# A change to a kernel

A Trainium2 kernel in raw Bass. Each change is traced through the code before it is run; then its result is given, and at the end why.

## The inputs

From the reference program:

~~~python
kernel_name = 'mk_perceiver_d2_seqx_r8_da69f1'
~~~

The reference program's inputs, by name, type and shape:

~~~text
x: float32 [2, 128, 128]
ctx_1024: float32 [2, 2048, 128]
mask_Bx1xSxS2_ff0: float32 [2, 1, 128, 2048]
L0_xattn_wq: float32 [128, 16, 8]
L0_xattn_wk: float32 [128, 16, 8]
L0_xattn_wv: float32 [128, 16, 8]
L0_xattn_wo: float32 [16, 8, 128]
L0_attn_W_dq: float32 [64, 128]
L0_attn_W_uq: float32 [128, 64]
L0_attn_W_dkv: float32 [64, 128]
L0_attn_W_uk: float32 [128, 64]
L0_attn_W_uv: float32 [128, 64]
L0_attn_W_o: float32 [128, 128]
L0_ffn_W: float32 [8, 128, 128]
L0_ffn_b: float32 [8, 128]
L0_ffn_logits: float32 [8]
L0_ffn_u: float32 [8]
L1_xattn_Wq: float32 [128, 128]
L1_xattn_Wk: float32 [128, 128]
L1_xattn_Wv: float32 [128, 128]
L1_xattn_Wo: float32 [128, 128]
L1_xattn_bo: float32 [128]
L1_attn_attn_w: float32 [384, 128]
L1_attn_attn_b: float32 [384]
L1_attn_out_w: float32 [128, 128]
L1_attn_out_b: float32 [128]
L1_ffn_router_weight: float32 [16, 128]
L1_ffn_e_bias: float32 [16]
L1_ffn_gate_w: float32 [16, 64, 128]
L1_ffn_up_w: float32 [16, 64, 128]
L1_ffn_down_w: float32 [16, 128, 64]
L1_ffn_sh_gate_w: float32 [128, 128]
L1_ffn_sh_up_w: float32 [128, 128]
L1_ffn_sh_down_w: float32 [128, 128]
~~~

## The kernel

This version passes the check below. Parts that the changes do not touch are left out, as marked.

~~~python
from contextlib import ExitStack
import numpy as np
import concourse.bass as bass
from concourse import mybir
F32 = mybir.dt.float32
BF16 = mybir.dt.bfloat16
U16 = mybir.dt.uint16
U32 = mybir.dt.uint32
I32 = mybir.dt.int32
ALU = mybir.AluOpType
ACT = mybir.ActivationFunctionType
AX = mybir.AxisListType
P = 128
B = 2
H = 16
HD = P // H
SK = 2048
NP = H // 2
NN = NP * B
KB = SK // P
PARTS = 3
SLOTS = [(0, 0), (0, 1), (0, 2), (1, 0), (1, 1), (2, 0)]
K_TIMES = [sum(kp == part for kp, _ in SLOTS) for part in range(PARTS)]
K_LOADS = 2 * PARTS
HR = len(SLOTS) * HD
HOFF = 64
VW = 17
VP = 32
U = 4
E = 16
FB = E * 64 // P
FB1 = FB + 1
GROUPS = 4
SCALE = float(HD) ** -0.5
BIG = 3.0e38
BIGHALF = 2.0e38
EPS = 1e-5
ROUTED_SCALE = 2.5
PK_A = dict(x=0, wq0=256, wk0=384, wv0=512, wo0=640, ident=768)
PK_A_W = 896
PK_B = dict(wk1=0, wv1=128, wq1=256, wo1=384, w_oT=512, w_uv=640, w_uk=704, aq=768, ak=896, av=1024,
            aoT=1152, router=1280, hsel=1296, qsel=1300, sel_o=1304, bq=1322, bk=1323)
PK_B_W = 1324
PK_C = dict(w_dq=0, w_uqT=128, w_dkv=256)
PK_C_W = 384
PK_R = dict(u=0, logits=8, bo1=16, bv=144, bout=272, ebias=400, ones=416)
PK_R_W = 544
PK_M = dict(gate=0, up=1152, down=2304)
PK_M_W = 3456
K1_BANK = (0, 1, 2, 3, 3, 5, 2, 3)
SUB_POOL = ()
C_EXP = 4
C_PV = 16
C_DIV = 2
def perceiver_kernel(nc, packA, packB, packC, packR, packM, ffnW, ffnb, mask, ctxT, selq_d, rep_d, out):
    with ExitStack() as ctx:
        def sb(name, shape, dt=F32):
            return ctx.enter_context(nc.sbuf_tensor(name, shape, dt))
        sems = {}
        def S(name):
            if name not in sems:
                sems[name] = ctx.enter_context(nc.semaphore(name))
            return sems[name]
        bank = ctx.enter_context(nc.psum_tensor("bank", [P, 8, 512], F32))
        kscr = nc.dram_tensor("k_scratch", (2, B, PARTS, H, HD, SK), BF16, kind="Internal").ap()
        wA = sb("wA", [P, PK_A_W])
        wB = sb("wB", [P, PK_B_W])
        wC = sb("wC", [64, PK_C_W])
        wR = sb("wR", [1, PK_R_W])
        wM = sb("wM", [P, PK_M_W])
        ctxT_s = sb("ctxT_s", [P, B * SK])
        mask_s = sb("mask_s", [P, B, SK])
        selq = sb("selq", [P, PARTS * NP * P], BF16)
        rep = sb("rep", [PARTS * E, FB * P], BF16)
        ident_b = sb("ident_b", [P, P], BF16)
        two_ident = sb("two_ident", [P, 2, P])
        kparts = sb("kparts", [P, PARTS, B * SK], BF16)
        k_rest = [sb(f"k_rest{i}", [P, 512]) for i in range(2)]
        v_all = [sb(f"v_all{l}", [P, NP, B, KB, VW]) for l in range(2)]
        kpair = [sb(f"kpair{i}", [P, SK], BF16) for i in range(U)]
        vpair = [sb(f"vpair{i}", [P, KB, VP]) for i in range(2)]
        q_rest = sb("q_rest", [P, B * P])
        q_parts = sb("q_parts", [P, PARTS, B * P], BF16)
        q_max = [sb(f"q_max{i}", [P, 2 * P], BF16) for i in range(2)]
        q_exp = [sb(f"q_exp{i}", [P, 2 * P], BF16) for i in range(2)]
        mx = [sb(f"mx{i}", [P, 2, 2]) for i in range(2)]
        negm = sb("negm", [P, 2])
        m_rows = [sb(f"m_rows{i}", [P, P], BF16) for i in range(2)]
        probs = sb("probs", [P, 4, 512])
        o_sb = [sb(f"o_sb{i}", [P, 2 * P]) for i in range(2)]
        o_rec = sb("o_rec", [P, 2])
        onorm = sb("onorm", [P, B, P])
        oT = sb("oT", [P, B * P])
        x = wA[:, 0:B * P].rearrange("p (b d) -> p b d", b=B)
        st = sb("st", [P, B, 6])
        mv = sb("mv", [P, B, 2])
        ve = sb("ve", [P, B])
        mhalf = sb("mhalf", [P, B])
        y0 = sb("y0", [P, B])
        yt = sb("yt", [P, B])
        rstd = sb("rstd", [P, B])
        xn = sb("xn", [P, B, P])
        xnT = sb("xnT", [P, B * P])
        dead_v = v_all[0][:, :, :, :, :].rearrange("p a b k w -> p (a b k w)")
        kexp = dead_v[:, 0:B * 4 * P].rearrange("p (b j k) -> p b j k", b=B, j=4)
        qexp = dead_v[:, B * 4 * P + B * H * VP:2 * B * 4 * P + B * H * VP].rearrange("p (b g q) -> p b g q", b=B, g=4)
        v32 = dead_v[:, B * 4 * P:B * 4 * P + B * H * VP].rearrange("p (b h w) -> p b h w", b=B, h=H)
        s_sb = sb("s_sb", [P, 2 * 4, 512])
        pT = mask_s[:, :, :].rearrange("p b (w n) -> p (b w) n", n=512)
        o_flat = sb("o_flat", [P, B, 512])
        s_mx = sb("s_mx", [P, 8, 4])
        s_rec = sb("s_rec", [P, B, H])
        att = sb("att", [P, B, P])
        attT = sb("attT", [P, B * P])
        w_g = sb("w_g", [P, P])
        w_gT = sb("w_gT", [P, P])
        k_effT = sb("k_effT", [64, P])
        v_eff = sb("v_eff", [64, P])
        wk_eff = sb("wk_eff", [P, P])
        wv_eff = sb("wv_eff", [P, P])
        gum = sb("gum", [1, 64])
        gidx = sb("gidx", [1, 8], U32)
        wsel = sb("wsel", [P, P])
        bsel = sb("bsel", [P, P])
        biases = sb("biases", [P, 3, P])
        flag_f = sb("flag_f", [P, 2])
        flag_i = sb("flag_i", [1, 1], I32)
        ones_col = sb("ones_col", [P, 1])
        r_e = sb("r_e", [P, B, E])
        r_sc = sb("r_sc", [P, B, E])
        r_scb = sb("r_scb", [P, B, E])
        r_six = sb("r_six", [P, B * GROUPS, 6])
        r_gs = sb("r_gs", [P, B, 8])
        r_v8 = sb("r_v8", [P, B, 8])
        r_top = sb("r_top", [P, B, 8])
        r_top4 = sb("r_top4", [P, B, 8])
        r_mr = sb("r_mr", [P, B, 8])
        r_gm = sb("r_gm", [P, B, 8])
        r_msk = sb("r_msk", [P, B, E])
        r_mr2 = sb("r_mr2", [P, B, E])
        r_sum = sb("r_sum", [P, B])
        comb = sb("comb", [P, B, E])
        comb_rest = sb("comb_rest", [P, B, E])
        comb_parts = sb("comb_parts", [P, B, PARTS, E], BF16)
        combT = sb("combT", [PARTS * E, B * P], BF16)
        f_t = s_sb[:, :, :].rearrange("p w n -> p (w n)")[:, 0:FB1 * 256].rearrange("p (f t) -> p f t", t=256)
        f_h = dead_v[:, 0:FB1 * 256].rearrange("p (f t) -> p f t", t=256)
        f_a = kpair[0][:, :].bitcast(F32)[:, 0:512].rearrange("p (i t) -> p i t", i=2)
        f_c = pT[:, 0:4, :].rearrange("p w (i t) -> p (w i) t", t=256)
        def A_(k, w=P):
            return wA[:, PK_A[k]:PK_A[k] + w]
        def B_(k, w=P):
            return wB[:, PK_B[k]:PK_B[k] + w]
        def C_(k):
            return wC[:, PK_C[k]:PK_C[k] + P]
        def R_(k, w=P):
            return wR[0:1, PK_R[k]:PK_R[k] + w]
        ident = A_("ident")
        ones_row = R_("ones")
        sel_o = B_("sel_o", 18).rearrange("p (a c) -> p a c", a=2)
        WK = [A_("wk0"), B_("wk1")]
        WV = [A_("wv0"), B_("wv1")]
        WQ = [A_("wq0"), B_("wq1")]
        WO = [A_("wo0"), B_("wo1")]
        def r_bank(k):
            return 2 if k % 2 else 7
        def k_bank(l, c):
            return K1_BANK[c] if l else 4 + c % 4
        def v_bank(l, c):
            return 7 - c % 2 if l else 2 + c % 2
        block = ctx.enter_context(nc.Block())
        @block.sync
        def _(sp):
            sp.dma_start(wA[:, :], packA).then_inc(S("in_A"), 16)
            for c in range(4):
                sp.dma_start(ctxT_s[:, c * 1024:(c + 1) * 1024], ctxT[:, c * 1024:(c + 1) * 1024]) \
                    .then_inc(S(f"in_ctx{c}"), 16)
            for b in range(B):
                sp.dma_start(mask_s[:, b, :], mask[b, 0, :, :]).then_inc(S("in_mask"), 16)
            def store_k(l, b):
                for half in range(2):
                    sp.wait_ge(S("k_low"), 8 * l + 4 * b + 2 * half + 2)
                    t = half * SK // 2
                    for kp in range(PARTS):
                        sp.dma_start(kscr[l, b, kp, :, :, t:t + SK // 2],
                                     kparts[:, kp, b * SK + t:b * SK + t + SK // 2]).then_inc(S(f"k_stored{b}"), 16)
            def load_k(l, p, b, u):
                for a in range(2):
                    row = a * HOFF
                    for kp in range(PARTS):
                        times = K_TIMES[kp]
                        src = kscr[l, b, kp, bass.ds(p * 2 + a, 1), :, :].rearrange("h d t -> (h d) t")
                        src = src.unsqueeze(0).to_broadcast([times, HD, SK])
                        sp.dma_start(kpair[u][row:row + times * HD, :], src).then_inc(S(f"k_loaded{u}"), 16)
                        row += times * HD
            def first_k(l, n):
                sp.wait_ge(S(f"k_stored{n % B}"), 16 * 2 * PARTS * (l + 1))
                if l:
                    sp.wait_ge(S("b_done"), 8 * (NN * l + n - 3))
                else:
                    sp.wait_ge(S("k_ones"), U)
                load_k(l, n // B, n % B, n)
            def cross_k(l):
                with sp.Fori(0, 3) as i:
                    for u in range(U):
                        sp.wait_ge(S("b_done"), i * 32 + (8 * (NN * l + u) + 1))
                        load_k(l, i * 2 + (u + 3) // 2, (u + 3) % B, (u + 3) % U)
                sp.wait_ge(S("b_done"), 8 * (NN * l + 12))
                load_k(l, NP - 1, 1, 3)
            store_k(0, 0)
            sp.dma_start(selq[:, :].bitcast(U16), selq_d).then_inc(S("in_selq"), 16)
            store_k(0, 1)
            for n in range(2):
                first_k(0, n)
            sp.dma_start(wB[:, :], packB).then_inc(S("in_B"), 16)
            first_k(0, 2)
            sp.dma_start(biases[:, :, :].rearrange("p k d -> p (k d)"),
                         packR[0:1, PK_R["bo1"]:PK_R["bo1"] + 3 * P].to_broadcast([P, 3 * P])).then_inc(S("in_bias"), 16)
            sp.dma_start(wC[:, :], packC).then_inc(S("in_C"), 16)
            cross_k(0)
            sp.dma_start(wM[:, :], packM).then_inc(S("in_M"), 16)
            sp.dma_start(rep[:, :].bitcast(U16), rep_d).then_inc(S("in_M"), 16)
            sp.wait_ge(S("idx"), 1)
            idx = sp.value_load(gidx[0:1, 0:1], min_val=0, max_val=7)
            sp.dma_start(wsel[:, :], ffnW[bass.ds(idx, 1), :, :]).then_inc(S("in_sel"), 16)
            sp.dma_start(bsel[:, :], ffnb[bass.ds(idx, 1), :].to_broadcast([P, P])).then_inc(S("in_sel"), 16)
            store_k(1, 0)
            for n in (0, 2):
                first_k(1, n)
            store_k(1, 1)
            first_k(1, 1)
            cross_k(1)
            sp.wait_ge(S("y_ready"), 2)
            sp.dma_start(out.rearrange("b t d -> t b d"), x).then_inc(S("out_done"), 16)
            sp.wait_ge(S("out_done"), 16)
        @block.gpsimd
        def _(pool):
            pool.memset(mhalf[:, :], -0.5).then_inc(S("mhalf"), 1)
            two_ones = float(np.array([0x3F80, 0x3F80], np.uint16).view(np.float32)[0])
            for i in range(U):
                pool.memset(kpair[i][:, :].bitcast(F32), two_ones).then_inc(S("k_ones"), 1)
            for i in range(2):
                pool.memset(vpair[i][:, :, :], 0.0).then_inc(S("v_zero"), 1)
            def norm(ph):
                pool.wait_ge(S(f"{ph}_var"), 1)
                pool.tensor_tensor(y0[:, :], ve[:, :], mhalf[:, :], ALU.pow).then_inc(S(f"{ph}_y0"), 1)
            def prep_k(l, c):
                pool.wait_ge(S("k_mid"), 8 * l + c + 1)
                cols = slice(c * 512, (c + 1) * 512)
                pool.tensor_tensor(kparts[:, 2, cols], k_rest[c % 2][:, :], kparts[:, 1, cols], ALU.subtract) \
                    .then_inc(S("k_low"), 1)
            def cross_v(l):
# ... lines 253 to 255 left out
                def one(n, pp, u):
                    pool.wait_ge(S("pv_done"), n * 4 + (C_PV + 4 * NN * l - 4))
                    pool.tensor_copy(vpair[u % 2][:, :, 0:VW], pp).then_inc(S("v_pair"), 1)
                vl = v_all[l][:, :, :, :, :].rearrange("p a b k w -> p (a b k w)")
                with pool.Fori(0, 4) as i:
                    for u in range(U):
                        W = KB * VW
                        src = vl[:, bass.ds(i * (U * W) + u * W, W)].rearrange("p (k w) -> p k w", w=VW)
                        one(i * U + u, src, u)
            def causal(l):
                for w in range(8):
# ... lines 267 to 271 left out
                    if l and w == 2:
# ... lines 273 to 276 left out
                        pool.tensor_tensor(v, v, bias.to_broadcast([P, B, H, HD]), ALU.add).then_inc(S("v_biased"), 1)
                    if w - 1 in SUB_POOL:
                        pool.wait_ge(S("s_max"), 8 * l + w)
                        v = s_sb[:, w - 1, :].rearrange("p (h k) -> p h k", h=4)
# ... lines 281 to 315 left out
        def _(act):
            act.dma_start(wR[:, :], packR).then_inc(S("in_R"), 16)
            chain = [0]
            def link(ins):
                chain[0] += 1
                ins.then_inc(S("act_link"), 1)
                act.wait_ge(S("act_link"), chain[0])
            def copy(dst, src, scale=1.0):
                return act.activation(dst, src, ACT.Copy, scale=scale)
            def prep_k(l, c):
                k = 8 * l + c
                act.wait_ge(S("k_proj"), k + 1)
                if l and c % 4 == 0:
                    act.wait_ge(S(f"k_stored{c // 4}"), 16 * 2 * PARTS)
                copy(kparts[:, 0, c * 512:(c + 1) * 512], bank[:, k_bank(l, c), :]).then_inc(S("k_high"), 1)
            def prep_v(l, c):
                act.wait_ge(S("v_proj"), 8 * l + c + 1)
                b, kb = c // 4, (c % 4) * 4
                copy(v_all[l][:, :, b, kb:kb + 4, 0:16].rearrange("p a k w -> p k a w"),
                     bank[:, v_bank(l, c), :].rearrange("p (k a w) -> p k a w", k=4, a=NP)).then_inc(S("v_copied"), 1)
            def norm(ph):
                act.wait_ge(S(f"{ph}_xnTp"), 1)
                copy(xnT[:, :], bank[:, 0, 0:256]).then_inc(S(f"{ph}_xnT"), 1)
            def query(l):
                act.wait_ge(S("q_proj"), l + 1)
                copy(q_parts[:, 0, :], bank[:, 1, 0:256], SCALE).then_inc(S("q_high"), 1)
            def cross(l):
                g0 = NN * l
                def put_q(dst):
                    copy(dst[0:64, 0:P], bank[0:64, 6, 0:P])
                    return copy(dst[64:P, P:2 * P], bank[64:P, 6, 0:P])
                def put_qm(n, u):
                    act.wait_ge(S("qm_rows"), n + (g0 + 1))
                    put_q(q_max[u % 2]).then_inc(S("qm_put"), 1)
                def put_qe(n, u):
                    act.wait_ge(S("qe_rows"), n + (g0 + 1))
                    put_q(q_exp[u % 2]).then_inc(S("qe_put"), 1)
                def take_o(n, u):
                    act.wait_ge(S("pv_done"), n * 4 + (C_PV + 4 * g0))
                    copy(o_sb[(u + 1) % 2][:, :], bank[:, 7, 0:256]).then_inc(S("o_taken"), 1)
                def exp_unit(n, j):
                    act.wait_ge(S("b_done"), n * 8 + (8 * g0 + j + 1))
                    if j % 2 == 0:
                        act.wait_ge(S("pv_done"), n * 4 + (C_PV + 4 * g0 + j // 2 - 1))
                    act.activation(probs[:, j % 4, :], bank[:, 4 + j % 2, :], ACT.Exp).then_inc(S("exp_done"), 1)
                def body(n, v, qm=True, qe=True):
                    for j in range(8):
                        exp_unit(n, j)
                        if j == 1:
                            if qm:
                                put_qm(n + 2, v + 2)
                            if v:
                                take_o(n, v)
                        if j == 6 and qe:
                            put_qe(n + 1, v + 1)
                        if l == 0 and isinstance(n, int) and (n, j) in k1_after:
                            prep_k(1, k1_after[n, j])
# ... lines 373 to 386 left out
            def self_attention(l):
                def s_copy(w):
                    act.wait_ge(S("s_done"), 8 * l + w + 1)
                    copy(s_sb[:, w, :], bank[:, 4 + w % 4, :]).then_inc(S("s_copied"), 1)
                def s_exp(w):
                    done = sum(k in SUB_POOL for k in range(w + 1))
                    if w in SUB_POOL:
                        act.wait_ge(S("s_sub_pool"), len(SUB_POOL) * l + done)
                    else:
                        act.wait_ge(S("s_sub"), (8 - len(SUB_POOL)) * l + w + 1 - done)
                    act.activation(s_sb[:, w, :], s_sb[:, w, :], ACT.Exp).then_inc(S("s_exp"), 1)
                def p_copy(w):
                    act.wait_ge(S("p_trans"), 8 * l + w + 1)
                    copy(pT[:, w, :], bank[:, w % 2, :]).then_inc(S("p_copied1"), 1)
# ... lines 401 to 460 left out
            def tanh(f):
                act.wait_ge(S("f_done"), f + 1)
                act.activation(f_t[:, f, :], bank[:, 3 + f % 4, 0:256], ACT.Tanh, scale=0.5) \
                    .then_inc(S("f_tanh"), 1)
# ... lines 465 to 475 left out
        def _(dve):
            chain = [0]
            def link(ins):
                chain[0] += 1
                ins.then_inc(S("dve_link"), 1)
                dve.wait_ge(S("dve_link"), chain[0])
            V = nc.vector
# ... lines 483 to 492 left out
            def fold(step):
                dve.wait_ge(S(f"fold{step}"), 1)
                if step == 1:
                    V.tensor_copy(w_g[:, :], bank[:, 4, 0:P])
                    V.tensor_copy(w_gT[:, :], bank[:, 4, P:2 * P])
                    V.tensor_copy(v_eff[:, :], bank[0:64, 4, 2 * P:3 * P]).then_inc(S("fold1_c"), 1)
                elif step == 2:
                    V.tensor_copy(wv_eff[:, :], bank[:, 5, 0:P])
                    V.tensor_copy(k_effT[:, :], bank[0:64, 5, P:2 * P]).then_inc(S("fold2_c"), 1)
                else:
                    V.tensor_copy(wk_eff[:, :], bank[:, 4, 0:P]).then_inc(S("fold3_c"), 1)
# ... lines 504 to 522 left out
            def prep_k(l, c):
                k = 8 * l + c
                cols = slice(c * 512, (c + 1) * 512)
                dve.wait_ge(S("k_high"), k + 1)
                if k >= 2:
                    dve.wait_ge(S("k_low"), k - 1)
                V.tensor_tensor(k_rest[c % 2][:, :], bank[:, k_bank(l, c), :], kparts[:, 0, cols], ALU.subtract) \
                    .then_inc(S("k_rest1"), 1)
                dve.wait_ge(S("k_rest1"), k + 1)
                V.tensor_copy(kparts[:, 1, cols], k_rest[c % 2][:, :]).then_inc(S("k_mid"), 1)
            def query(l):
                dve.wait_ge(S("q_high"), l + 1)
                link(V.scalar_tensor_tensor(q_rest[:, :], bank[:, 1, 0:256], SCALE, q_parts[:, 0, :],
                                            ALU.mult, ALU.subtract))
                link(V.tensor_copy(q_parts[:, 1, :], q_rest[:, :]))
                V.tensor_tensor(q_parts[:, 2, :], q_rest[:, :], q_parts[:, 1, :], ALU.subtract) \
                    .then_inc(S("q_split"), 1)
            def cross(l):
                g0 = NN * l
                def maxima(n, u, w):
                    dve.wait_ge(S("a_done"), n * 4 + (4 * g0 + w + 1))
                    V.tensor_reduce(mx[u % 2][:, w // 2, w % 2:w % 2 + 1],
                                    bank[:, 2 * (w % 2):2 * (w % 2) + 2, :], AX.XY, ALU.max) \
                        .then_inc(S("max_done"), 1)
                def rows(n, u):
                    m3 = m_rows[u % 2][:, :].rearrange("q (a r) -> q a r", a=2)
                    dve.wait_ge(S("max_done"), n * 4 + (4 * g0 + 4))
                    V.tensor_reduce(negm[:, :], mx[u % 2][:, :, :], AX.X, ALU.max, negate=True) \
                        .then_inc(S("neg_done"), 1)
                    dve.wait_ge(S("neg_done"), n + (g0 + 1))
                    V.tensor_copy(m3[:, :, HR], negm[:, :]).then_inc(S("m_high"), 1)
                    dve.wait_ge(S("m_high"), n + (g0 + 1))
                    V.tensor_tensor(m3[:, :, HR + 1], negm[:, :], m3[:, :, HR], ALU.subtract) \
                        .then_inc(S("m_rows"), 1)
                def divide(n, off, b):
                    ps = bank[:, 6, 256:256 + 18].rearrange("p (a c) -> p a c", a=2)
                    dve.wait_ge(S("o_heads"), n + 16 * l)
                    V.reciprocal(o_rec[:, :], ps[:, :, HD]).then_inc(S("o_rec"), 1)
                    dve.wait_ge(S("o_rec"), n + 16 * l)
                    dst = onorm[:, b, bass.ds(off, 16)].rearrange("p (a d) -> p a d", a=2)
                    V.tensor_tensor(dst, ps[:, :, 0:HD], o_rec[:, :].unsqueeze(2).to_broadcast([P, 2, HD]), ALU.mult) \
                        .then_inc(S("o_div"), 1)
# ... lines 565 to 599 left out
            def self_attention(l, within=None):
# ... lines 601 to 612 left out
                def s_max(w):
                    dve.wait_ge(S("s_masked"), 8 * l + w + 1)
                    V.tensor_reduce(s_mx[:, w, :], s_sb[:, w, :].rearrange("p (h k) -> p h k", h=4), AX.X, ALU.max) \
                        .then_inc(S("s_max"), 1)
                def s_sub(w):
                    dve.wait_ge(S("s_max"), 8 * l + w + 1)
                    v = s_sb[:, w, :].rearrange("p (h k) -> p h k", h=4)
                    V.tensor_tensor(v, v, s_mx[:, w, :].unsqueeze(2).to_broadcast([P, 4, P]), ALU.subtract) \
                        .then_inc(S("s_sub"), 1)
                def p_copy(w):
                    dve.wait_ge(S("p_trans"), 8 * l + w + 1)
                    V.tensor_copy(pT[:, w, :], bank[:, w % 2, :]).then_inc(S("p_copied0"), 1)
                for w in range(8 + 4):
                    if w < 8:
                        s_max(w)
                        if w not in SUB_POOL:
                            s_sub(w)
                    if w >= 4 and (w - 4) % 2 == 0:
# ... lines 631 to 651 left out
            def gum_sum():
                dve.wait_ge(S("gum_exp"), 1)
                V.tensor_reduce(gum[:, 32:33], gum[:, 24:32], AX.X, ALU.add).then_inc(S("gum_sum"), 1)
# ... lines 655 to 674 left out
            def add_bias(bias, ready):
                ready()
                link(V.tensor_tensor(x[:, :, :], x[:, :, :], bias.unsqueeze(1).to_broadcast([P, B, P]), ALU.add))
            def n1_before():
                fold(2)
                prep_k(1, 4)
            def n1_after():
                fold(3)
                prep_k(1, 5)
# ... lines 684 to 754 left out
        def _(pe):
            T = nc.tensor
            def mm(out_, lhsT, rhs, start=True, stop=True, **kw):
                return T.matmul(out_, lhsT=lhsT, rhs=rhs, start=start, stop=stop, **kw)
            def prep_k(l, c):
                k = 8 * l + c
                if l == 0:
                    pe.wait_ge(S(f"in_ctx{c // 2}"), 16)
                before = [e for e in range(c) if k_bank(l, e) == k_bank(l, c)]
                if before:
                    pe.wait_ge(S("k_rest1"), 8 * l + before[-1] + 1)
                mm(bank[:, k_bank(l, c), :], WK[l], ctxT_s[:, c * 512:(c + 1) * 512]).then_inc(S("k_proj"), 1)
            def prep_v(l, c):
                k = 8 * l + c
                if c >= 2:
                    pe.wait_ge(S("v_copied"), k - 1)
                for i in range(4):
                    last = mm(bank[:, v_bank(l, c), i * P:(i + 1) * P],
                              ctxT_s[:, c * 512 + i * P:c * 512 + (i + 1) * P], WV[l])
                last.then_inc(S("v_proj"), 1)
            def norm(ph):
                for b in range(B):
                    pe.wait_ge(S(f"{ph}_xn"), b + 1)
                    last = T.transpose(bank[:, 0, b * P:(b + 1) * P], xn[:, b, :], ident)
                last.then_inc(S(f"{ph}_xnTp"), 1)
                pe.wait_ge(S(f"{ph}_xnT"), 1)
            def query(l):
                mm(bank[:, 1, 0:256], WQ[l], xnT[:, :]).then_inc(S("q_proj"), 1)
            def cross(l, masked):
                g0 = NN * l
                def put(p_off, b, done, extra=None):
                    for s in range(PARTS):
                        last = mm(bank[:, 6, 0:P], selq[:, bass.ds(p_off + s * NP * P, P)],
                                  q_parts[:, s, b * P:(b + 1) * P], start=(s == 0),
                                  stop=(s == PARTS - 1 and extra is None))
                    if extra is not None:
                        last = mm(bank[:, 6, 0:P], extra, ident_b[:, :], start=False, stop=True)
                    last.then_inc(S(done), 1)
                def put_max(n, p_off, b):
                    put(p_off, b, "qm_rows")
                def put_exp(n, p_off, u):
                    pe.wait_ge(S("m_rows"), n + (g0 + 1))
                    put(p_off, u % 2, "qe_rows", m_rows[u % 2][:, :])
# ... lines 798 to 811 left out
                def b_unit(n, u, j):
                    if j == 0:
                        pe.wait_ge(S("qe_put"), n + (g0 + 1))
                    pe.wait_ge(S("exp_done"), n * 8 + (C_EXP + 8 * g0 + j - 1))
                    for i in range(2):
                        c = 2 * j + i
                        o = bank[:, 4 + j % 2, i * 256:(i + 1) * 256]
                        last = mm(o, kpair[u % U][:, c * P:(c + 1) * P], q_exp[u % 2][:, :], stop=not masked)
                        if masked:
                            last = mm(o, mask_s[:, u % 2, c * P:(c + 1) * P],
                                      two_ident[:, :, :].rearrange("p a q -> p (a q)"), start=False)
                    last.then_inc(S("b_done"), 1)
                def pv_group(n, u, k):
                    if k == 0:
                        pe.wait_ge(S("v_pair"), n + (g0 + 1))
                        if not (isinstance(n, int) and n + l == 0):
                            pe.wait_ge(S("o_taken"), n + 16 * l)
                    pe.wait_ge(S("exp_done"), n * 8 + (C_EXP + 8 * g0 + 2 * k + 2))
                    for t in range(4):
                        c = 4 * k + t
                        last = mm(bank[t * 32:(t + 1) * 32, 7, 0:256], vpair[u % 2][:, c, :],
                                  probs[:, (c // 2) % 4, (c % 2) * 256:(c % 2 + 1) * 256],
                                  start=(k == 0), stop=(k == KB // 4 - 1))
                    last.then_inc(S("pv_done"), 1)
                def heads(n, u):
                    pe.wait_ge(S("o_taken"), n + 16 * l)
                    pe.wait_ge(S("o_div"), n + (16 * l + C_DIV - 1))
                    for a in range(2):
                        last = mm(bank[:, 6, 256 + 9 * a:256 + 9 * (a + 1)], o_sb[(u + 1) % 2][:, a * P:(a + 1) * P],
                                  sel_o[:, a, :])
                    last.then_inc(S("o_heads"), 1)
                def p_of(i, k):
                    return i * (2 * P) + (k // 2) * P
# ... lines 845 to 923 left out
                def scores(w):
                    b, g = w // 4, w % 4
                    pe.wait_ge(S("qexp"), 2 * l + b + 1)
                    pe.wait_ge(S("kexp"), 2 * l + b + 1)
                    if w >= 4:
                        pe.wait_ge(S("s_copied"), 8 * l + w - 3)
                    mm(bank[:, 4 + w % 4, :], qexp[:, b, g, :],
                       kexp[:, b, :, :].rearrange("p j k -> p (j k)")).then_inc(S("s_done"), 1)
                def transposes(w):
                    pe.wait_ge(S("s_exp"), 8 * l + w + 1)
                    if w >= 2:
                        pe.wait_ge(S(f"p_copied{w % 2}"), 4 * l + w // 2)
                    for h in range(4):
                        last = T.transpose(bank[:, w % 2, h * P:(h + 1) * P], s_sb[:, w, h * P:(h + 1) * P], ident)
                    last.then_inc(S("p_trans"), 1)
                def values(w):
                    b, g = w // 4, w % 4
                    pe.wait_ge(S(f"p_copied{w % 2}"), 4 * l + w // 2 + 1)
                    for t in range(4):
                        last = mm(bank[t * 32:(t + 1) * 32, 2 + b, g * P:(g + 1) * P], v32[:, b, 4 * g + t, :],
                                  pT[:, w, t * P:(t + 1) * P])
                    last.then_inc(S("pv_self"), 1)
                def back(b):
                    pe.wait_ge(S("o_flat"), 2 * l + b + 1)
                    for g in range(4):
                        last = T.transpose(bank[:, 5 + b, g * P:(g + 1) * P], o_flat[:, b, g * P:(g + 1) * P], ident)
                    last.then_inc(S("o_back"), 1)
# ... lines 951 to 1033 left out
            def inner(f):
                if f >= 4:
                    pe.wait_ge(S("f_inner"), f - 3)
                o = bank[:, 3 + f % 4, :]
                for k, c in (("gate", 0), ("up", 256)):
                    w = wM[:, PK_M[k] + f * P:PK_M[k] + (f + 1) * P]
                    last = mm(o[:, c:c + 256], w, xnT[:, :])
                last.then_inc(S("f_done"), 1)
            def weights(k):
                if k >= 2:
                    pe.wait_ge(S("f_weight"), k - 1)
                for i in range(2):
                    last = mm(bank[:, r_bank(k), i * 256:(i + 1) * 256],
                              rep[:, (2 * k + i) * P:(2 * k + i + 1) * P], combT[:, :])
                last.then_inc(S("rep_done"), 1)
            def down(f, first, final):
                pe.wait_ge(S("f_scaled"), f + 1) if f < FB else pe.wait_ge(S("f_inner"), FB1)
                for b in range(B):
                    last = mm(bank[:, b, 0:P], f_h[:, f, b * P:(b + 1) * P],
                              wM[:, PK_M["down"] + f * P:PK_M["down"] + (f + 1) * P], start=first, stop=final)
                return last
# ... lines 1055 to 1072 left out
def v_scratch(t):
    return t[:, :, :].rearrange("p w n -> p (w n)")
# ... lines 1075 to 1097 left out
def kernel(**inp):
# ... lines 1099 to 1126 left out
    for name, a in ins.items():
        a = np.ascontiguousarray(a)
        arrays["in_" + name] = a
        args.append(nc.dram_tensor("in_" + name, a.shape, mybir.dt.from_np(a.dtype), kind="ExternalInput").ap())
    out = nc.dram_tensor("out_0", (B, P, P), F32, kind="ExternalOutput").ap()
# ... lines 1132 to 1135 left out
~~~

## The check

Each version is built for the chip and then run in the instruction-level simulator with its race detector on. The run must end, and the outputs must be finite and agree with the reference within bounds. A version can fail by a data race, a semaphore race, a deadlock, NaN or inf, wrong values, a read of memory that it has not written, or a refusal by the build. The simulator fills memory that was never written with NaN and refuses most reads of bytes that still belong to an earlier tile. The race detector takes semaphore waits and drains, with what follows from them, as order. Queue order serves between TensorE's matmuls and transposes, except in the row-tile case below; on another engine it does not order a compute instruction's write after an earlier compute instruction's read, whatever the distance. It also counts as data races, when nothing orders them, two engines on one PSUM bank and 32-partition quadrant, reads included; two matmuls from different row tiles of one tiling mode into one bank and quadrant; and two Pool instructions in which different Q7 cores both read or both write the same 16 partitions, the cores being counted from each operand's start partition. A wait on an engine's compute instruction covers its earlier compute instructions. Most reads of SBUF or PSUM bytes last written under another tensor's name are refused, padding included.

## Change 1, to the kernel above

~~~diff
--- before.py
+++ after.py
@@ -48,7 +48,7 @@
 PK_M = dict(gate=0, up=1152, down=2304)
 PK_M_W = 3456
 K1_BANK = (0, 1, 2, 3, 3, 5, 2, 3)
-SUB_POOL = ()
+SUB_POOL = (1, 3, 5, 7)
 C_EXP = 4
 C_PV = 16
 C_DIV = 2
~~~

### Trace

1. One hunk, one line: `SUB_POOL` goes from empty to `(1, 3, 5, 7)`. It steers the Pool branch `if w - 1 in SUB_POOL`, the ACT wait in `s_exp`, and the DVE test `if w not in SUB_POOL`. Touched: `s_sb` windows 1, 3, 5, 7, `s_mx`, and semaphores `s_sub`, `s_sub_pool`, `s_max`. No PSUM bank, shape or memory allocation changes.

2. DVE side. The loop runs `for w in range(8 + 4)`, with `s_max(w)` for w below 8 and `s_sub(w)` only for w in {0, 2, 4, 6}. So `s_max` still rises by 8 a layer, and `s_sub` now rises by 4 a layer. The removed `s_sub` calls for odd w take with them their wait `S("s_max"), 8 * l + w + 1`.

3. Do the even windows' waits on ACT still match? `done` counts members up to w. For l=0: w=0 gives 8-4 times 0, plus 1-0 = 1; w=2 gives 3-1 = 2; w=4 gives 5-2 = 3; w=6 gives 7-3 = 4. For l=1: w=0 gives 4+1 = 5 and w=6 gives 4+4 = 8. Each equals the number of even subtractions made, so this half closes on `(8 - len(SUB_POOL)) * l + w + 1 - done`.

4. What do the odd windows wait for? `act.wait_ge(S("s_sub_pool"), len(SUB_POOL) * l + done)`. For l=0: w=1 needs 1, w=3 needs 2, w=5 needs 3, w=7 needs 4. For l=1: 5, 6, 7, 8. Four increments a layer are therefore needed from Pool.

5. Is the Pool data access ordered? The branch for window w-1 begins with `pool.wait_ge(S("s_max"), 8 * l + w)`. At w=2, l=0 it waits for 2, which is `s_max(1)`: that max has read `s_sb` window 1 and written `s_mx[:, 1, :]`. DVE's maxima wait on `s_masked`, so the masking precedes them. Layer 1's rewrite of `s_mx` also follows a `s_masked` wait of that layer, and Pool's masking in layer 1 comes after its layer-0 subtraction in its stream. The Trainium skill warns that consecutive Pool instructions do not order different Q7 cores; here each operand is in SBUF and spans the same 128 partitions, so each core reads its own. GpSimd touches no PSUM in this branch. The subtraction itself is left out, along with its increment.

6. How often does the Pool branch run? The loop is `for w in range(8):`. First trip w=0: w-1 = -1, no. w=1: 0, no. w=2: 1, yes. w=3: 2, no. w=4: 3, yes. w=6: 5, yes. Last trip w=7: 6, no. Window 7 would need w=8, which `range(8)` never reaches. So the printed branch is entered three times a layer, for 1, 3 and 5. Contrast the DVE loop, which extends to `range(8 + 4)` for its lagging work.

7. Does another printed line subtract window 7? DVE skips it by `if w not in SUB_POOL`. ACT's `s_exp(7)` only waits. Part of `causal` after the branch is left out; any tail for window 7 there is not visible, and is not assumed.

8. Consequence at l=0: `s_sub_pool` reaches 3, while `s_exp(7)` waits for 0 + 4 = 4. Could a layer-1 increment meet it? Layer-1's Pool branch for window 1 waits on `s_max` of 10, whose maxima need layer-1 scores copied by ACT in `s_copy`. ACT is one instruction stream standing at the `s_exp(7)` wait of layer 0, so those copies do not come. The wait cannot be met.

9. What hangs behind it: PE's `transposes(7)` waits for `s_exp` of 8, so `p_trans` stays below 8, `p_copy(7)` never starts, and `values(7)` never runs. The output DMA on the sync queue waits for `y_ready`, which follows the attention.

10. Forecast: the ordering of the moved subtractions for 1, 3 and 5 holds on the printed lines. The count for window 7 does not: three increments against a wait for four, on every schedule. A hang in layer 0's self-attention comes first; the remaining doubt is the unseen end of `causal`.

Verdict before the run: it deadlocks (chance of passing: 14 in 100).

### Result

The version deadlocked.

~~~text
DeadlockException: Deadlock detected!
simulate(): machine quiescent with 31 timeline(s) still parked — deadlock:
  core 0 I-1281: parked on SemWait { wait: SyncWait { sync_type: semaphore, id: 140, ant_name: Some("s_sub_pool"), wait_mode: sem_ge_imm, wait_value: Some(4), wait_reg: None }, receive_overhead_ns: 8 }
  core 0 I-2188: parked on SemWait { wait: SyncWait { sync_type: semaphore, id: 233, ant_name: Some("o_back"), wait_mode: sem_ge_imm, wait_value: Some(1), wait_reg: None }, receive_overhead_ns: 7 }
[cut]
~~~

## Trying a fix

Steps 6 and 8 found this fault. The message's `s_sub_pool` wait of 4 is `s_exp(7)` in layer 0, while `range(8)` enters Pool's branch only for windows 1, 3 and 5. The separate `o_back` wait of 1 is a follower; the message is cut.

~~~diff
--- before.py
+++ after.py
@@ -276,4 +276,9 @@
                         bias = biases[:, 1, :].rearrange("p (h d) -> p h d", h=H).unsqueeze(1)
                         pool.tensor_tensor(v, v, bias.to_broadcast([P, B, H, HD]), ALU.add).then_inc(S("v_biased"), 1)
+                    if w == 7 and w in SUB_POOL:
+                        pool.wait_ge(S("s_max"), 8 * l + 8)
+                        tail = s_sb[:, w, :].rearrange("p (h k) -> p h k", h=4)
+                        pool.tensor_tensor(tail, tail, s_mx[:, w, :].unsqueeze(2).to_broadcast([P, 4, P]), ALU.subtract) \
+                            .then_inc(S("s_sub_pool"), 1)
                     if w - 1 in SUB_POOL:
                         pool.wait_ge(S("s_max"), 8 * l + w)
~~~

The last trip now subtracts window 7 after its maximum, giving four increments a layer, so `s_exp(7)` can finish in both layers. The new wait is safe if the left-out lines at the head of the trip mask window 7, which is likely but unseen. A later race or an unprinted tail for the same window could still show. The subtraction has the same operands as the DVE form, which makes a pass more likely than not. Chance of passing: 80 in 100.

The patched version passed the check.

The run confirms that a fourth Pool subtraction per layer clears the deadlock; the patched version was not run on a chip. It cures the fault and keeps all four odd windows on Pool. It gives up the one-trip lag for window 7, whose wait for `s_max` now falls in the trip w = 7 itself. The forecast guessed that left-out lines at the head of that trip mask window 7; the pass agrees with that, since `s_max(7)` waits for `s_masked`.

## Why change 1 failed

The deciding rule is the code's own count: a wait for at least a count is met only if the printed and left-out increments can reach it, and a branch that tests `w - 1` inside `range(8)` never sees the last window. Before the change the empty tuple left all eight subtractions to DVE, so this branch was never entered. A chip would hang too (not run): the Trainium skill's page on debugging hangs names unsatisfiable semaphore waits as a cause.

The trace in hindsight. The forecast was right. Step 6 decided it, by running the loop to its last trip, and step 8 set the increments against the wait. Step 5 leaned on the left-out Pool masking and subtraction, and step 9's link from the attention to `y_ready` on lines not printed; neither carries the verdict. Step 7's doubt, a possible tail after the loop in `causal`, is settled by the result: nothing raised `s_sub_pool` to 4. The patched version's pass supports the ordering of the lagged subtractions in the simulator only.

To carry over. When a tuple moves work to a loop that handles it one trip late, run that loop's last trip and check that the last index is still reached; count its increments against the consumer's wait.
